# A change to a kernel

A Trainium2 kernel in raw Bass. Each change is traced through the code before it is run; then its result is given, and at the end why.

## The inputs

The reference program's inputs, by name, type and shape:

~~~text
x: float32 [32, 32, 128]
ctx_1024: float32 [32, 257, 128]
L0_xattn_wq: float32 [128, 128]
L0_xattn_bq: float32 [128]
L0_xattn_wk: float32 [128, 128]
L0_xattn_bk: float32 [128]
L0_xattn_wv: float32 [128, 128]
L0_xattn_bv: float32 [128]
L0_xattn_wo: float32 [128, 128]
L0_xattn_bo: float32 [128]
L0_attn_WA: float32 [128, 128]
L0_attn_WB: float32 [128, 128]
L0_attn_WAf: float32 [128, 128]
L0_attn_WBf: float32 [128, 128]
L0_attn_w1: float32 [1, 128]
L0_attn_w2: float32 [1, 128]
L0_attn_b: float32 [1]
L0_attn_Wc: float32 [1, 128]
L0_ffn_gate_kernel: float32 [128, 8]
L0_ffn_w0: float32 [8, 128, 512]
L0_ffn_w1: float32 [8, 128, 512]
L0_ffn_wo: float32 [8, 512, 128]
~~~

## The kernel

This version passes the check below. Parts that the changes do not touch are left out, as marked.

~~~python
from contextlib import ExitStack
import concourse.bass as bass
from concourse import mybir
F32 = mybir.dt.float32
BF16 = mybir.dt.bfloat16
I32 = mybir.dt.int32
U32 = mybir.dt.uint32
ALU = mybir.AluOpType
ACT = mybir.ActivationFunctionType
AX = mybir.AxisListType
B, SQ, D = 32, 32, 128
SKV = 257
KEYS = 256
H, HD = 16, 8
G, J = 4, 4
TOK = B * SQ
NT = TOK // 128
BPT = 128 // SQ
E, F, FC = 8, 512, 4
HALF = TOK // 2
TOPK = 2
SLOT_TILES = (TOPK * TOK + E * 127) // 128
SLOT_BUFS = 4
ROW = D + 2
EPS = 1e-5
Q_SCALE = float(HD) ** -0.5
W_Q, W_K, W_V, W_O, W_B, W_BF = (slice(n * D, (n + 1) * D) for n in range(6))
V_BQ, V_BK, V_W1, V_W2, V_B = (slice(n, n + 1) for n in range(5))
def build(nc, x, ctx_keys, ctx_last, weights, vectors, rows, gate, w01, wo, out):
    with ExitStack() as stack:
        def sb(name, shape, dt=F32):
            return stack.enter_context(nc.sbuf_tensor(name, shape, dt))
        def sem(name):
            return stack.enter_context(nc.semaphore(name))
        x_tok = sb("x_tok", [128, NT, D])
        x1_tok = sb("x1_tok", [128, NT, D])
        x2_tok = sb("x2_tok", [128, NT, D])
        w_sb = sb("w_sb", [128, 6 * D])
        vec_sb = sb("vec_sb", [128, 5])
        row_sb = sb("row_sb", [128, 2, D])
        gate_sb = sb("gate_sb", [128, E])
        last_sb = sb("last_sb", [128, B])
        last_rep = sb("last_rep", [128, B, SQ])
        ident = sb("ident", [128, 128])
        head_mask = sb("head_mask", [128, H])
        expert_no = sb("expert_no", [128, E])
        norm_tok = sb("norm_tok", [128, NT, D])
        norm_ft = sb("norm_ft", [128, TOK])
        stats = sb("stats", [128, NT, 6])
        mean_var = sb("mean_var", [128, NT, 2])
        var_eps = sb("var_eps", [128, NT])
        minus_half = sb("minus_half", [128, NT])
        rstd = sb("rstd", [128, NT])
        q_ft = sb("q_ft", [128, TOK])
        k_last = sb("k_last", [128, B])
        v_last = sb("v_last", [128, NT, D])
        ctx_sb = [sb(f"ctx_sb{n}", [128, KEYS]) for n in range(BPT)]
        k_sb = [sb(f"k_sb{n}", [128, SKV]) for n in range(2)]
        v_sb = [sb(f"v_sb{n}", [128, 2, D]) for n in range(2)]
        qbd_sb = [sb(f"qbd_sb{n}", [128, H, SQ]) for n in range(2)]
        neg_max = [sb(f"neg_max{n}", [128, G]) for n in range(2)]
        p_sb = [sb(f"p_sb{n}", [128, G, SKV]) for n in range(2)]
        pt_sb = [sb(f"pt_sb{n}", [128, 2, G * 128]) for n in range(2)]
        sum_last = sb("sum_last", [128, 2, B, G])
        sum_last_tok = sb("sum_last_tok", [128, 2, NT, H])
        r_sum = sb("r_sum", [128, NT, H])
# ... lines 67 to 79 left out
        before = sb("before", [128, 128], BF16)
# ... lines 81 to 106 left out
        table = nc.dram_tensor("table", (SLOT_TILES * 128, ROW), F32).ap()
        bank = [stack.enter_context(nc.psum_tensor(f"bank{n}", [128, 512], F32)) for n in range(8)]
        s_bank = bank[0:4]
        pt_bank = bank[4:6]
        kv_bank = bank[6]
        o_bank = bank[7]
        x_in, w_in, vec_in, row_in, gate_in, last_in = (
            sem(n) for n in ("x_in", "w_in", "vec_in", "row_in", "gate_in", "last_in"))
        ctx_in = [sem(f"ctx_in{n}") for n in range(BPT)]
        expert_in, table_cleared, rows_scattered, out_started = (
            sem(n) for n in ("expert_in", "table_cleared", "rows_scattered", "out_started"))
        slot_in = [sem(f"slot_in{n}") for n in range(SLOT_BUFS)]
        out_done = sem("out_done")
        kv_done, k_ready, k_last_ready, v_ready, qbd_ready = (
            sem(n) for n in ("kv_done", "k_ready", "k_last_ready", "v_ready", "qbd_ready"))
        scores_done, max_ready, probs_ready, pt_done, pt0_ready, pt1_ready = (
            sem(n) for n in ("scores_done", "max_ready", "probs_ready", "pt_done", "pt0_ready", "pt1_ready"))
        last_kept, pv_done, o_taken = (sem(n) for n in ("last_kept", "pv_done", "o_taken"))
        slot_turned, slot_ft_ready, gate_half_done, up_half_done, silu_ready, hid_ready = (
            sem(n) for n in ("slot_turned", "slot_ft_ready", "gate_half_done", "up_half_done",
                             "silu_ready", "hid_ready"))
        meta_kept = sem("meta_kept")
        hid_turned, hid_ft_ready, y_done, y_ready = (
            sem(n) for n in ("hid_turned", "hid_ft_ready", "y_done", "y_ready"))
# ... lines 131 to 135 left out
        pre_done, q_ready, v_last_ready, kl_ready = (
            sem(n) for n in ("pre_done", "q_ready", "v_last_ready", "kl_ready"))
# ... lines 138 to 145 left out
        block = stack.enter_context(nc.Block())
        def tile(t):
            return slice(t * 128, (t + 1) * 128)
        def slot_loads(s):
            return 16 * (s // SLOT_BUFS + 1)
        @block.sync
        def _(sp):
            sp.dma_start(x_tok[:], x.rearrange("(t p) d -> p t d", p=128)).then_inc(x_in, 16)
            sp.dma_start(w_sb[:], weights).then_inc(w_in, 16)
            sp.dma_start(vec_sb[:], vectors).then_inc(vec_in, 16)
            sp.dma_start(last_sb[:], ctx_last).then_inc(last_in, 16)
            for k in range(BPT):
# ... lines 158 to 161 left out
            sp.dma_start(table.rearrange("(s p) r -> p s r", p=128),
                         empty_row[:].unsqueeze(1).to_broadcast([128, SLOT_TILES, ROW])).then_inc(table_cleared, 16)
            sp.dma_start(w01_sb[:, 0, :, :], w01[0]).then_inc(expert_in, 16)
            sp.dma_start(wo_sb[:, 0, :, :], wo[0]).then_inc(expert_in, 16)
            with sp.Fori(1, B // BPT) as i:
                for k in range(BPT):
                    sp.wait_ge(kv_done, BPT * i + (k - BPT + 1))
                    sp.dma_start(ctx_sb[k][:], ctx_keys[:, BPT * i + k, :]).then_inc(ctx_in[k], 16)
                sp.dma_start(w01_sb[:, bass.ds(i, 1), :, :].rearrange("p e m f -> p (e m f)"),
                             w01[bass.ds(i, 1)].rearrange("e p m f -> p (e m f)")).then_inc(expert_in, 16)
                sp.dma_start(wo_sb[:, bass.ds(i, 1), :, :].rearrange("p e c d -> p (e c d)"),
                             wo[bass.ds(i, 1)].rearrange("e p c d -> p (e c d)")).then_inc(expert_in, 16)
            sp.wait_ge(x2_ready, 1)
            sp.dma_start(out.rearrange("(t p) d -> p t d", p=128), x2_tok[:]).then_inc(out_started, 16)
            sp.wait_ge(rows_scattered, 16 * TOPK * NT)
            for s in range(SLOT_TILES):
                if s >= SLOT_BUFS:
                    sp.wait_ge(slot_turned, s - SLOT_BUFS + 1)
                    sp.wait_ge(meta_kept, s - SLOT_BUFS + 1)
                sp.dma_start(slot_sb[s % SLOT_BUFS][:], table[tile(s), :]).then_inc(slot_in[s % SLOT_BUFS], 16)
            sp.wait_ge(out_done, 16 * SLOT_TILES)
        @block.gpsimd
        def _(pool):
            steps = [0]
            def own(ins):
                steps[0] += 1
                ins.then_inc(pool_step, 1)
                pool.wait_ge(pool_step, steps[0])
            def inverse_root(nth):
                pool.wait_ge(var_ready, nth)
                pool.tensor_tensor(rstd[:], var_eps[:], minus_half[:], ALU.pow).then_inc(rstd_ready, 1)
            own(pool.memset(minus_half[:], -0.5))
            inverse_root(1)
            own(pool.memset(ident[:], 0.0))
            pool.affine_select(out=ident[:], in_=ident[:], compare_op=ALU.not_equal, fill=1.0, base=0,
                               pattern=[[-1, 128]], channel_multiplier=1).then_inc(consts_ready, 1)
            own(pool.memset(head_mask[:], 1.0))
            own(pool.affine_select(out=head_mask[:], in_=head_mask[:], compare_op=ALU.is_ge, fill=0.0,
                                   base=0, pattern=[[-HD, H]], channel_multiplier=1))
            own(pool.affine_select(out=head_mask[:], in_=head_mask[:], compare_op=ALU.is_ge, fill=0.0,
                                   base=HD - 1, pattern=[[HD, H]], channel_multiplier=-1))
            pool.wait_ge(last_in, 16)
            pool.tensor_copy(last_rep[:], last_sb[:].unsqueeze(2).to_broadcast([128, B, SQ])
                             ).then_inc(last_rep_ready, 1)
            pool.iota(expert_no[:], [[1, E]], base=0, channel_multiplier=0,
                      allow_small_or_imprecise_dtypes=True).then_inc(consts_ready, 1)
            own(pool.memset(empty_row[:], 0.0))
            pool.memset(empty_row[:, D + 1:ROW], float(TOK)).then_inc(empty_ready, 1)
            pool.iota(rows_tok[:, :, :, D + 1], [[128, NT], [0, TOPK]], base=0, channel_multiplier=1,
                      allow_small_or_imprecise_dtypes=True).then_inc(consts_ready, 1)
            pool.iota(tile_starts[:], [[128, E]], base=0, channel_multiplier=0,
                      allow_small_or_imprecise_dtypes=True).then_inc(consts_ready, 1)
            pool.iota(tile_no[:], [[1, SLOT_TILES]], base=0, channel_multiplier=0,
                      allow_small_or_imprecise_dtypes=True).then_inc(consts_ready, 1)
            pool.memset(ones[:], 1.0).then_inc(consts_ready, 1)
            own(pool.memset(before[:], 1.0))
            own(pool.memset(expert_before[:], 1.0))
            pool.affine_select(out=before[:], in_=before[:], compare_op=ALU.is_gt, fill=0.0, base=0,
                               pattern=[[1, 128]], channel_multiplier=-1).then_inc(consts_ready, 1)
            pool.affine_select(out=expert_before[:], in_=expert_before[:], compare_op=ALU.is_gt, fill=0.0,
                               base=0, pattern=[[1, E], [-1, E]], channel_multiplier=0).then_inc(consts_ready, 1)
            pool.wait_ge(q_ready, 1)
            pool.wait_ge(kl_ready, 1)
            def batch(i, k, first=False):
                p = k % 2
                if not (first and k < 2):
                    pool.wait_ge(scores_done, G * BPT * i + G * (k - 1))
                pool.tensor_copy(k_sb[p][:, KEYS:SKV], k_last[:, bass.ds(BPT * i + k, 1)]
                                 ).then_inc(k_last_ready, 1)
                q = q_ft[:, bass.ds(SQ * BPT * i + SQ * k, SQ)].unsqueeze(1).to_broadcast([128, H, SQ])
                m = head_mask[:].unsqueeze(2).to_broadcast([128, H, SQ])
                pool.tensor_tensor(qbd_sb[p][:], q, m, ALU.mult).then_inc(qbd_ready, 1)
            def keep_last(i, k):
                pool.wait_ge(probs_ready, G * BPT * i + G * (k + 1))
                pool.tensor_copy(sum_last[:, 1, bass.ds(BPT * i + k, 1), :].rearrange("p a g -> p (a g)"),
                                 p_sb[k % 2][:, :, KEYS]).then_inc(last_kept, 1)
            batch(0, 0, True)
            batch(0, 1, True)
            for k in range(2, BPT):
                batch(0, k, True)
                keep_last(0, k - 2)
            with pool.Fori(1, B // BPT) as i:
                for k in range(BPT):
                    batch(i, k)
                    if k < 2:
# ... lines 247 to 253 left out
            pool.tensor_tensor(x1_tok[:], x_tok[:], row_sb[:, 1, :].unsqueeze(1).to_broadcast([128, NT, D]),
                               ALU.add).then_inc(xbo_ready, 1)
            inverse_root(2)
            u = norm_ft[:].rearrange("p (b q) -> p b q", q=SQ)
            pool.wait_ge(norm_ft_ready, 4)
            pool.tensor_copy(xf_ft[:, :, 0:1], u[:, :, 0:1]).then_inc(edges_ready, 1)
            pool.tensor_copy(xb_ft[:, :, SQ - 1:SQ], u[:, :, SQ - 1:SQ]).then_inc(edges_ready, 1)
            inverse_root(3)
            pool.wait_ge(normed, 3)
# ... lines 263 to 273 left out
            for s in range(SLOT_TILES):
# ... lines 275 to 279 left out
                pool.indirect_dma_start(
                    out, bass.IndirectOffsetOnAxis(y_tok[s % 2][:], 0), y_sb[s % 2][:], None,
                    bounds_check=last_token, oob_is_err=False, compute_op=ALU.add).then_inc(out_done, 16)
        @block.scalar
        def _(act):
            act.wait_ge(vec_in, 16)
            act.wait_ge(pre_done, 2)
            act.activation(k_last[:], kv_bank[:, 0:B], ACT.Identity, bias=vec_sb[:, V_BK]).then_inc(kl_ready, 1)
            for n in range(2):
                act.activation(v_last[:, 4 * n:4 * n + 4, :].rearrange("p t d -> p (t d)"), bank[2 + n][:],
                               ACT.Copy).then_inc(v_last_ready, 1)
            def keys_values(i, k, first=False):
                act.wait_ge(kv_done, BPT * i + (k + 1))
                if not (first and k < 2):
                    act.wait_ge(scores_done, G * BPT * i + G * (k - 1))
                act.activation(k_sb[k % 2][:, 0:KEYS], kv_bank[:, 0:KEYS], ACT.Identity,
                               bias=vec_sb[:, V_BK]).then_inc(k_ready, 1)
                if not (first and k < 2):
                    act.wait_ge(pv_done, BPT * i + (k - 1))
                act.activation(v_sb[k % 2][:].rearrange("p t d -> p (t d)"), kv_bank[:, KEYS:512],
                               ACT.Copy).then_inc(v_ready, 1)
            def softmax(i, k, first=False):
                p = k % 2
                if not (first and k < 2):
                    act.wait_ge(pt_done, 2 * BPT * i + 2 * (k - 1))
                    act.wait_ge(last_kept, BPT * i + (k - 1))
                for g in range(G):
                    act.wait_ge(max_ready, G * BPT * i + (G * k + g + 1))
                    act.activation(p_sb[p][:, g, :], s_bank[g][:, 0:SKV], ACT.Exp, bias=neg_max[p][:, g:g + 1],
                                   accum_out=sum_last[:, 0, bass.ds(BPT * i + k, 1), g]
                                   ).then_inc(probs_ready, 1)
            def turned(i, k, first=False):
                act.wait_ge(pt_done, 2 * BPT * i + 2 * (k + 1))
                if not (first and k < 2):
                    act.wait_ge(pv_done, BPT * i + (k - 1))
                act.activation(pt_sb[k % 2][:, 1, :], pt_bank[1][:], ACT.Copy).then_inc(pt1_ready, 1)
            def group(i, first=False, last=False):
                for k in range(BPT):
                    if first and k == 0:
                        keys_values(i, 0, True)
                    softmax(i, k, first)
                    if not (last and k == BPT - 1):
                        keys_values(i if k < BPT - 1 else i + 1, (k + 1) % BPT, first and k < BPT - 1)
                    turned(i, k, first)
            group(0, first=True)
            with act.Fori(1, B // BPT - 1) as i:
                group(i)
            group(B // BPT - 1, last=True)
            for n in range(2):
                act.wait_ge(att_turned, n + 1)
                act.activation(att_ft[:, n * HALF:(n + 1) * HALF], bank[4 + n][:], ACT.Copy).then_inc(att_ft_ready, 1)
            act.wait_ge(norm_turned, 4)
            act.activation(norm_ft[:, HALF:TOK], bank[5][:], ACT.Copy).then_inc(norm_ft_ready, 1)
            for n in range(2):
                act.wait_ge(mix_done, n + 1)
# ... lines 335 to 337 left out
            act.wait_ge(mix2_done, 1)
            act.activation(gamma[:], bank[6][:, 0:NT], ACT.Sigmoid, bias=vec_sb[:, V_B]).then_inc(gamma_ready, 1)
            act.wait_ge(norm_turned, 6)
            act.activation(norm_ft[:, HALF:TOK], bank[5][:], ACT.Copy).then_inc(norm_ft_ready, 1)
            act.wait_ge(top_ready, 1)
            for c in range(TOPK):
                act.activation(rows_tok[:, :, c, D], top_d[:], ACT.Sigmoid,
                               scale=1.0 - 2.0 * c).then_inc(top_w_ready, 1)
            def slot_features(s):
                act.wait_ge(slot_turned, s + 1)
                if s >= 2:
                    act.wait_ge(up_half_done, s - 1)
                act.activation(slot_ft[s % 2][:], bank[7][:, 0:128], ACT.Copy).then_inc(slot_ft_ready, 1)
# ... lines 351 to 359 left out
        def _(pe):
            def turn(src, dst_banks, count_sem):
                for n in range(2):
                    for t in range(4):
                        last = pe.transpose(dst_banks[n][:, tile(t)], src[:, 4 * n + t, :], ident[:])
                    last.then_inc(count_sem, 1)
# ... lines 366 to 369 left out
            for t in range(NT):
                last = pe.matmul(bank[2 + t // 4][:, tile(t % 4)],
                                 last_rep[:, BPT * t:BPT * (t + 1), :].rearrange("p b q -> p (b q)"),
                                 w_sb[:, W_V], start=True, stop=True)
            last.then_inc(pre_done, 2)
            pe.wait_ge(consts_ready, 1)
            pe.wait_ge(normed, 1)
            turn(norm_tok, bank[4:6], norm_turned)
            for n in range(2):
                pe.wait_ge(norm_ft_ready, n + 1)
                pe.matmul(bank[n][:], w_sb[:, W_Q], norm_ft[:, n * HALF:(n + 1) * HALF],
                          start=True, stop=True).then_inc(pre_done, 1)
            def keys_values(i, k, first=False):
                if first and k == 0:
                    pe.wait_ge(kl_ready, 1)
                else:
                    pe.wait_ge(k_ready, BPT * i + k)
                    pe.wait_ge(v_ready, BPT * i + k)
                pe.wait_ge(ctx_in[k], 16 * i + 16)
                pe.matmul(kv_bank[:, 0:KEYS], w_sb[:, W_K], ctx_sb[k][:], start=True, stop=True)
                for t in range(2):
                    last = pe.matmul(kv_bank[:, KEYS + 128 * t:KEYS + 128 * (t + 1)], ctx_sb[k][:, tile(t)],
                                     w_sb[:, W_V], start=True, stop=True)
                last.then_inc(kv_done, 1)
            def scores(i, k, first=False):
                pe.wait_ge(k_ready, BPT * i + (k + 1))
                pe.wait_ge(k_last_ready, BPT * i + (k + 1))
                pe.wait_ge(qbd_ready, BPT * i + (k + 1))
                for g in range(G):
                    if first and k == 0:
                        if g == 0:
                            pe.wait_ge(q_ready, 1)
                            pe.wait_ge(v_last_ready, 2)
                    else:
                        pe.wait_ge(probs_ready, G * BPT * i + (G * (k - 1) + g + 1))
                    pe.matmul(s_bank[g][:, 0:SKV],
                              qbd_sb[k % 2][:, J * g:J * (g + 1), :].rearrange("p h q -> p (h q)"),
                              k_sb[k % 2][:], start=True, stop=True).then_inc(scores_done, 1)
            def turn_probs(i, k, first=False):
                pe.wait_ge(probs_ready, G * BPT * i + G * (k + 1))
                for t in range(2):
                    if not (first and k == 0):
                        pe.wait_ge((pt0_ready, pt1_ready)[t], BPT * i + k)
                    for g in range(G):
                        last = pe.transpose(pt_bank[t][:, tile(g)], p_sb[k % 2][:, g, tile(t)], ident[:])
                    last.then_inc(pt_done, 1)
            def weigh_values(i, k, first=False):
                pe.wait_ge(v_ready, BPT * i + (k + 1))
                pe.wait_ge(pt0_ready, BPT * i + (k + 1))
                pe.wait_ge(pt1_ready, BPT * i + (k + 1))
                if not (first and k == 0):
                    pe.wait_ge(o_taken, BPT * i + k)
                for g in range(G):
                    for t in range(2):
                        last = pe.matmul(o_bank[:, tile(g)], pt_sb[k % 2][:, t, tile(g)], v_sb[k % 2][:, t, :],
                                         start=(t == 0), stop=(t == 1))
                last.then_inc(pv_done, 1)
            def group(i, first=False, last=False):
                for k in range(BPT):
                    more = not (last and k == BPT - 1)
                    after = (i, k + 1) if k < BPT - 1 else (i + 1, 0)
                    turn_probs(i, k, first)
                    if more:
                        scores(*after)
                    weigh_values(i, k, first)
                    if more and not (last and k == BPT - 2):
                        keys_values(*((i, k + 2) if k < BPT - 2 else (i + 1, k - 2)))
            keys_values(0, 0, True)
            scores(0, 0, True)
            keys_values(0, 1)
            group(0, first=True)
            with pe.Fori(1, B // BPT - 1) as i:
                group(i)
            group(B // BPT - 1, last=True)
            pe.wait_ge(att_ready, 1)
            turn(att_tok, bank[4:6], att_turned)
# ... lines 446 to 454 left out
            for m in range(2):
                for n in range(2):
                    pe.matmul(bank[2 * m + n][:], w_sb[:, (W_B, W_BF)[m]], norm_ft[:, n * HALF:(n + 1) * HALF],
                              start=True, stop=True).then_inc(mix_done, 1)
            pe.wait_ge(xf_ready, 2)
            pe.wait_ge(s_ready, 1)
# ... lines 461 to 491 left out
            def turn_slots(s):
                pe.wait_ge(slot_in[s % SLOT_BUFS], slot_loads(s))
                if s >= 1:
                    pe.wait_ge(slot_ft_ready, s)
                pe.transpose(bank[7][:, 0:128], slot_sb[s % SLOT_BUFS][:, 0:D], ident[:]).then_inc(slot_turned, 1)
            def half_hidden(s, m):
                if m == 0:
                    pe.wait_ge(slot_ft_ready, s + 1)
                if s >= 2:
                    pe.wait_ge((silu_ready, hid_ready)[m], s - 1)
                pe.matmul(bank[2 * m + s % 2][:], slot_ft[s % 2][:],
                          w01_sb[:, bass.ds(expert[s], 1), m, :].rearrange("p e f -> p (e f)"),
                          start=True, stop=True).then_inc((gate_half_done, up_half_done)[m], 1)
            def turn_hidden(s):
                pe.wait_ge(hid_ready, s + 1)
                if s >= 1:
                    pe.wait_ge(hid_ft_ready, s)
                for c in range(FC):
                    last = pe.transpose(bank[4][:, tile(c)], hid_sb[s % 2][:, tile(c)], ident[:])
                last.then_inc(hid_turned, 1)
            def project(s):
                pe.wait_ge(hid_ft_ready, s + 1)
                if s >= 1:
                    pe.wait_ge(y_ready, s)
                for c in range(FC):
                    last = pe.matmul(bank[5][:, 0:D], hid_ft[s % 2][:, c, :],
                                     wo_sb[:, bass.ds(expert[s], 1), c, :].rearrange("p e d -> p (e d)"),
                                     start=(c == 0), stop=(c == FC - 1))
                last.then_inc(y_done, 1)
# ... lines 521 to 537 left out
        def _(dve):
            steps = [0]
            def own(ins):
                steps[0] += 1
                ins.then_inc(dve_step, 1)
                dve.wait_ge(dve_step, steps[0])
            def layer_norm(src, nth, dst):
# ... lines 545 to 549 left out
                own(last)
                dve.tensor_scalar(var_eps[:], mean_var[:, :, 1], EPS, None, ALU.add).then_inc(var_ready, 1)
                dve.wait_ge(rstd_ready, nth)
                for t in range(NT):
                    last = dve.tensor_scalar(dst[:, t, :], src[:, t, :], mean_var[:, t, 0:1],
                                             rstd[:, t:t + 1], ALU.subtract, ALU.mult)
                last.then_inc(normed, 1)
            dve.wait_ge(x_in, 16)
            layer_norm(x_tok, 1, norm_tok)
            for n in range(2):
                dve.wait_ge(norm_turned, n + 1)
                dve.tensor_copy(norm_ft[:, n * HALF:(n + 1) * HALF], bank[4 + n][:]).then_inc(norm_ft_ready, 1)
            dve.wait_ge(vec_in, 16)
            for n in range(2):
                dve.wait_ge(pre_done, 3 + n)
                last = dve.tensor_scalar(q_ft[:, n * HALF:(n + 1) * HALF], bank[n][:], vec_sb[:, V_BQ], Q_SCALE,
                                         ALU.add, ALU.mult)
            last.then_inc(q_ready, 1)
            def maxima(i, k):
                for g in range(G):
                    dve.wait_ge(scores_done, G * BPT * i + (G * k + g + 1))
                    dve.tensor_reduce(neg_max[k % 2][:, g:g + 1], s_bank[g][:, 0:SKV], AX.X, ALU.max,
                                      negate=True).then_inc(max_ready, 1)
            def turned(i, k, first=False):
                dve.wait_ge(pt_done, 2 * BPT * i + (2 * k + 1))
                if not (first and k < 2):
                    dve.wait_ge(pv_done, BPT * i + (k - 1))
                dve.tensor_copy(pt_sb[k % 2][:, 0, :], pt_bank[0][:]).then_inc(pt0_ready, 1)
            def take_output(i, k):
                dve.wait_ge(pv_done, BPT * i + (k + 1))
                for j in range(J):
                    src = diagonal(o_bank, j)
                    dst = att_tok[SQ * k:SQ * (k + 1), bass.ds(i, 1), :].rearrange(
                        "p t (g j d) -> p (t g) j d", g=G, j=J)[:, :, j, :]
                    last = dve.tensor_copy(dst, src)
                last.then_inc(o_taken, 1)
            def diagonal(tensor, j):
                ap = tensor[SQ * j:SQ * (j + 1), HD * j:HD * (j + 1)].copy()
                (row, p), (one, d) = ap.ap
                return bass.AP(ap.tensor, ap.offset, [[row, p], [128 + J * HD, G], [one, d]])
            def group(i, first=False, last=False):
                for k in range(BPT):
                    if first and k == 0:
                        maxima(0, 0)
                    turned(i, k, first)
                    if not (last and k == BPT - 1):
                        maxima(*((i, k + 1) if k < BPT - 1 else (i + 1, 0)))
                    take_output(i, k)
            group(0, first=True)
            with dve.Fori(1, B // BPT - 1) as i:
                group(i)
            group(B // BPT - 1, last=True)
            dve.wait_ge(last_kept, B)
            for j in range(J):
# ... lines 604 to 612 left out
            vl = v_last[:].rearrange("p t (h d) -> p t h d", d=HD)
            dve.wait_ge(v_last_ready, 2)
            own(dve.reciprocal(r_sum[:], sum_last_tok[:, 0, :, :]))
            own(dve.tensor_tensor(vl, vl, sum_last_tok[:, 1, :, :].unsqueeze(3).to_broadcast(heads), ALU.mult))
# ... lines 617 to 619 left out
            dve.tensor_tensor(att_tok[:], att_tok[:], row_sb[:, 0, :].unsqueeze(1).to_broadcast([128, NT, D]),
                              ALU.add).then_inc(att_ready, 1)
            dve.wait_ge(xbo_ready, 1)
            dve.wait_ge(wo_done, 1)
# ... lines 624 to 628 left out
            dve.wait_ge(norm_turned, 3)
            dve.tensor_copy(norm_ft[:, 0:HALF], bank[4][:]).then_inc(norm_ft_ready, 1)
            for n in range(2):
                dve.wait_ge(mix_done, 3 + n)
# ... lines 633 to 637 left out
            dve.tensor_tensor(s_ft[:].rearrange("p (b q) -> p b q", q=SQ), xf_ft[:], xb_ft[:],
                              ALU.add).then_inc(s_ready, 1)
            dve.wait_ge(gamma_ready, 1)
            dve.wait_ge(mix2_done, 2)
# ... lines 642 to 650 left out
            own(last)
            dve.tensor_tensor(x2_tok[:], x2_tok[:], x1_tok[:], ALU.add).then_inc(x2_ready, 1)
            dve.wait_ge(x2_ready, 1)
            layer_norm(x2_tok, 3, rows_tok[:, :, 0, 0:D])
            dve.wait_ge(norm_turned, 5)
            dve.tensor_copy(norm_ft[:, 0:HALF], bank[4][:]).then_inc(norm_ft_ready, 1)
            dve.wait_ge(logits_done, 1)
            own(dve.tensor_copy(logits[:].rearrange("p t e -> p (t e)"), bank[7][:, 0:NT * E]))
            for t in range(NT):
                last = dve.max(top[:, t, :], logits[:, t, :])
            own(last)
            dve.tensor_tensor(top_d[:], top[:, :, 0], top[:, :, 1], ALU.subtract).then_inc(top_ready, 1)
            for t in range(NT):
                last = dve.max_index(top_at[:, t, :], top[:, t, :], logits[:, t, :])
# ... lines 665 to 671 left out
            own(last)
            dve.tensor_tensor(chosen[:], pick[:, 0, :, :], pick[:, 1, :, :], ALU.add).then_inc(chosen_ready, 1)
            ee = [128, E, E]
            dve.wait_ge(ranks_done, 2)
# ... lines 676 to 695 left out
            def keep_meta(s):
                dve.wait_ge(slot_in[s % SLOT_BUFS], slot_loads(s))
                dve.tensor_copy(slot_meta[:, s, :], slot_sb[s % SLOT_BUFS][:, D:ROW]).then_inc(meta_kept, 1)
            def hidden_features(s):
                dve.wait_ge(hid_turned, s + 1)
                if s >= 2:
                    dve.wait_ge(y_done, s - 1)
                dve.tensor_copy(hid_ft[s % 2][:].rearrange("p c r -> p (c r)"), bank[4][:]).then_inc(hid_ft_ready, 1)
            def weigh_output(s):
                dve.wait_ge(y_done, s + 1)
                dve.wait_ge(meta_kept, s + 1)
                if s >= 2:
                    dve.wait_ge(out_done, 16 * (s - 1))
                dve.tensor_copy(y_tok[s % 2][:], slot_meta[:, s, 1:2])
                dve.tensor_scalar(y_sb[s % 2][:], bank[5][:, 0:D], slot_meta[:, s, 0:1], None,
                                  ALU.mult).then_inc(y_ready, 1)
            keep_meta(0)
            for s in range(SLOT_TILES):
# ... lines 714 to 721 left out
                dve.tensor_tensor(hid_sb[s % 2][:], silu_sb[s % 2][:], bank[2 + s % 2][:],
                                  ALU.mult).then_inc(hid_ready, 1)
                if s >= 1:
                    weigh_output(s - 1)
            hidden_features(SLOT_TILES - 1)
            weigh_output(SLOT_TILES - 1)
def kernel(**inputs):
    import numpy as np
    import concourse.bacc as bacc
    from concourse.bass_utils import run_bass_kernel_spmd
    a = {name: np.asarray(value) for name, value in inputs.items()}
    ctx = a["ctx_1024"].transpose(2, 0, 1)
    arrays = {
        "x": a["x"].reshape(TOK, D),
        "ctx_keys": ctx[:, :, 0:KEYS],
        "ctx_last": ctx[:, :, KEYS],
        "weights": np.concatenate([a["L0_xattn_wq"].T, a["L0_xattn_wk"].T, a["L0_xattn_wv"].T,
                                   a["L0_xattn_wo"].T, a["L0_attn_WB"].T, a["L0_attn_WBf"].T], axis=1),
        "vectors": np.stack([a["L0_xattn_bq"], a["L0_xattn_bk"], a["L0_attn_w1"][0], a["L0_attn_w2"][0],
                             np.broadcast_to(a["L0_attn_b"], (D,))], axis=1),
        "rows": np.stack([a["L0_xattn_bv"], a["L0_xattn_bo"]]),
        "gate": a["L0_ffn_gate_kernel"],
        "w01": np.stack([a["L0_ffn_w0"], a["L0_ffn_w1"]], axis=2),
        "wo": a["L0_ffn_wo"].reshape(E, FC, 128, D).transpose(0, 2, 1, 3),
    }
    arrays = {name: np.ascontiguousarray(value) for name, value in arrays.items()}
    nc = bacc.Bacc("TRN2", target_bir_lowering=False, num_devices=1)
    args = [nc.dram_tensor(name, v.shape, mybir.dt.from_np(v.dtype), kind="ExternalInput").ap()
            for name, v in arrays.items()]
    out = nc.dram_tensor("out", (TOK, D), F32, kind="ExternalOutput").ap()
# ... lines 752 to 755 left out
~~~

## The check

Each version is built for the chip and then run in the instruction-level simulator with its race detector on. The run must end, and the outputs must be finite and agree with the reference within bounds. A version can fail by a data race, a semaphore race, a deadlock, NaN or inf, wrong values, a read of memory that it has not written, or a refusal by the build. The simulator fills memory that was never written with NaN and refuses most reads of bytes that still belong to an earlier tile.

## Change 1, to the kernel above

~~~diff
--- before.py
+++ after.py
@@ -2,6 +2,7 @@
 import concourse.bass as bass
 from concourse import mybir
 F32 = mybir.dt.float32
+F32R = mybir.dt.float32r
 BF16 = mybir.dt.bfloat16
 I32 = mybir.dt.int32
 U32 = mybir.dt.uint32
@@ -10,6 +11,8 @@
 AX = mybir.AxisListType
 B, SQ, D = 32, 32, 128
 SKV = 257
+SKP = 258
+HF = D // 2
 KEYS = 256
 H, HD = 16, 8
 G, J = 4, 4
@@ -24,8 +27,8 @@
 ROW = D + 2
 EPS = 1e-5
 Q_SCALE = float(HD) ** -0.5
-W_Q, W_K, W_V, W_O, W_B, W_BF = (slice(n * D, (n + 1) * D) for n in range(6))
-V_BQ, V_BK, V_W1, V_W2, V_B = (slice(n, n + 1) for n in range(5))
+W_Q0, W_Q1, W_K, W_V, W_O, W_B, W_BF = (slice(n * D, (n + 1) * D) for n in range(7))
+V_BQ0, V_BQ1, V_BK, V_W1, V_W2, V_B = (slice(n, n + 1) for n in range(6))
 def build(nc, x, ctx_keys, ctx_last, weights, vectors, rows, gate, w01, wo, out):
     with ExitStack() as stack:
         def sb(name, shape, dt=F32):
@@ -35,14 +38,14 @@
         x_tok = sb("x_tok", [128, NT, D])
         x1_tok = sb("x1_tok", [128, NT, D])
         x2_tok = sb("x2_tok", [128, NT, D])
-        w_sb = sb("w_sb", [128, 6 * D])
-        vec_sb = sb("vec_sb", [128, 5])
+        w_sb = sb("w_sb", [128, 7 * D])
+        vec_sb = sb("vec_sb", [128, 6])
         row_sb = sb("row_sb", [128, 2, D])
         gate_sb = sb("gate_sb", [128, E])
         last_sb = sb("last_sb", [128, B])
         last_rep = sb("last_rep", [128, B, SQ])
         ident = sb("ident", [128, 128])
-        head_mask = sb("head_mask", [128, H])
+        head_mask = sb("head_mask", [128, H // 2])
         expert_no = sb("expert_no", [128, E])
         norm_tok = sb("norm_tok", [128, NT, D])
         norm_ft = sb("norm_ft", [128, TOK])
@@ -51,13 +54,17 @@
         var_eps = sb("var_eps", [128, NT])
         minus_half = sb("minus_half", [128, NT])
         rstd = sb("rstd", [128, NT])
-        q_ft = sb("q_ft", [128, TOK])
+        q_twice = sb("q_twice", [128, 2, TOK])
+        q_now = [sb(f"q_now{n}", [128, 2, SQ]) for n in range(2)]
+        q_parts = [sb(f"q_parts{n}", [128, 2, 2, SQ], F32R) for n in range(2)]
         k_last = sb("k_last", [128, B])
+        k_last_split = sb("k_last_split", [128, 2, B, 2], F32R)
         v_last = sb("v_last", [128, NT, D])
         ctx_sb = [sb(f"ctx_sb{n}", [128, KEYS]) for n in range(BPT)]
-        k_sb = [sb(f"k_sb{n}", [128, SKV]) for n in range(2)]
-        v_sb = [sb(f"v_sb{n}", [128, 2, D]) for n in range(2)]
-        qbd_sb = [sb(f"qbd_sb{n}", [128, H, SQ]) for n in range(2)]
+        k_sb = [sb(f"k_sb{n}", [128, KEYS]) for n in range(2)]
+        k_split = [sb(f"k_split{n}", [128, 2, SKP], F32R) for n in range(2)]
+        v_sb = [sb(f"v_sb{n}", [128, 2, D]) for n in range(BPT)]
+        qbd_sb = [sb(f"qbd_sb{n}", [128, 4, H // 2, SQ], F32R) for n in range(2)]
         neg_max = [sb(f"neg_max{n}", [128, G]) for n in range(2)]
         p_sb = [sb(f"p_sb{n}", [128, G, SKV]) for n in range(2)]
         pt_sb = [sb(f"pt_sb{n}", [128, 2, G * 128]) for n in range(2)]
@@ -117,8 +124,9 @@
             sem(n) for n in ("expert_in", "table_cleared", "rows_scattered", "out_started"))
         slot_in = [sem(f"slot_in{n}") for n in range(SLOT_BUFS)]
         out_done = sem("out_done")
-        kv_done, k_ready, k_last_ready, v_ready, qbd_ready = (
-            sem(n) for n in ("kv_done", "k_ready", "k_last_ready", "v_ready", "qbd_ready"))
+        kv_done, k_ready, kl_split_ready, k_last_ready, v_ready, q_parts_ready, qbd_ready = (
+            sem(n) for n in ("kv_done", "k_ready", "kl_split_ready", "k_last_ready", "v_ready", "q_parts_ready", "qbd_ready"))
+        k_high_ready, k_split_ready = sem("k_high_ready"), sem("k_split_ready")
         scores_done, max_ready, probs_ready, pt_done, pt0_ready, pt1_ready = (
             sem(n) for n in ("scores_done", "max_ready", "probs_ready", "pt_done", "pt0_ready", "pt1_ready"))
         last_kept, pv_done, o_taken = (sem(n) for n in ("last_kept", "pv_done", "o_taken"))
@@ -196,10 +204,12 @@
             pool.affine_select(out=ident[:], in_=ident[:], compare_op=ALU.not_equal, fill=1.0, base=0,
                                pattern=[[-1, 128]], channel_multiplier=1).then_inc(consts_ready, 1)
             own(pool.memset(head_mask[:], 1.0))
-            own(pool.affine_select(out=head_mask[:], in_=head_mask[:], compare_op=ALU.is_ge, fill=0.0,
-                                   base=0, pattern=[[-HD, H]], channel_multiplier=1))
-            own(pool.affine_select(out=head_mask[:], in_=head_mask[:], compare_op=ALU.is_ge, fill=0.0,
-                                   base=HD - 1, pattern=[[HD, H]], channel_multiplier=-1))
+            for h in range(2):
+                rows_h = head_mask[HF * h:HF * (h + 1), :]
+                own(pool.affine_select(out=rows_h, in_=rows_h, compare_op=ALU.is_ge, fill=0.0,
+                                       base=0, pattern=[[-HD, H // 2]], channel_multiplier=1))
+                own(pool.affine_select(out=rows_h, in_=rows_h, compare_op=ALU.is_ge, fill=0.0,
+                                       base=HD - 1, pattern=[[HD, H // 2]], channel_multiplier=-1))
             pool.wait_ge(last_in, 16)
             pool.tensor_copy(last_rep[:], last_sb[:].unsqueeze(2).to_broadcast([128, B, SQ])
                              ).then_inc(last_rep_ready, 1)
@@ -221,22 +231,32 @@
             pool.affine_select(out=expert_before[:], in_=expert_before[:], compare_op=ALU.is_gt, fill=0.0,
                                base=0, pattern=[[1, E], [-1, E]], channel_multiplier=0).then_inc(consts_ready, 1)
             pool.wait_ge(q_ready, 1)
-            pool.wait_ge(kl_ready, 1)
+            pool.wait_ge(kl_split_ready, 1)
             def batch(i, k, first=False):
                 p = k % 2
                 if not (first and k < 2):
                     pool.wait_ge(scores_done, G * BPT * i + G * (k - 1))
-                pool.tensor_copy(k_sb[p][:, KEYS:SKV], k_last[:, bass.ds(BPT * i + k, 1)]
-                                 ).then_inc(k_last_ready, 1)
-                q = q_ft[:, bass.ds(SQ * BPT * i + SQ * k, SQ)].unsqueeze(1).to_broadcast([128, H, SQ])
-                m = head_mask[:].unsqueeze(2).to_broadcast([128, H, SQ])
-                pool.tensor_tensor(qbd_sb[p][:], q, m, ALU.mult).then_inc(qbd_ready, 1)
+                q = q_twice[:, :, bass.ds(SQ * BPT * i + SQ * k, SQ)]
+                pool.tensor_copy(q_now[p][:], q)
+                pool.tensor_copy(q_parts[p][:, 0, :, :], q).then_inc(q_parts_ready, 1)
+                pool.wait_ge(q_parts_ready, 2 * BPT * i + (2 * k + 1))
+                pool.tensor_tensor(q_parts[p][:, 1, :, :], q_now[p][:], q_parts[p][:, 0, :, :], ALU.subtract
+                                   ).then_inc(q_parts_ready, 1)
+                pool.wait_ge(q_parts_ready, 2 * BPT * i + (2 * k + 2))
+                shape = [128, 4, H // 2, SQ]
+                pool.tensor_tensor(qbd_sb[p][:],
+                                   q_parts[p][:].rearrange("p s h q -> p (s h) q").unsqueeze(2).to_broadcast(shape),
+                                   head_mask[:].unsqueeze(1).unsqueeze(3).to_broadcast(shape),
+                                   ALU.mult).then_inc(qbd_ready, 1)
+                pool.tensor_copy(k_split[p][:, :, KEYS:SKP], k_last_split[:, :, bass.ds(BPT * i + k, 1), :]
+                                 .rearrange("p h a n -> p h (a n)")).then_inc(k_last_ready, 1)
             def keep_last(i, k):
                 pool.wait_ge(probs_ready, G * BPT * i + G * (k + 1))
                 pool.tensor_copy(sum_last[:, 1, bass.ds(BPT * i + k, 1), :].rearrange("p a g -> p (a g)"),
                                  p_sb[k % 2][:, :, KEYS]).then_inc(last_kept, 1)
             batch(0, 0, True)
             batch(0, 1, True)
+            pool.wait_ge(q_ready, 2)
             for k in range(2, BPT):
                 batch(0, k, True)
                 keep_last(0, k - 2)
@@ -291,12 +311,12 @@
             def keys_values(i, k, first=False):
                 act.wait_ge(kv_done, BPT * i + (k + 1))
                 if not (first and k < 2):
-                    act.wait_ge(scores_done, G * BPT * i + G * (k - 1))
+                    act.wait_ge(k_split_ready, BPT * i + (k - 1))
                 act.activation(k_sb[k % 2][:, 0:KEYS], kv_bank[:, 0:KEYS], ACT.Identity,
                                bias=vec_sb[:, V_BK]).then_inc(k_ready, 1)
-                if not (first and k < 2):
-                    act.wait_ge(pv_done, BPT * i + (k - 1))
-                act.activation(v_sb[k % 2][:].rearrange("p t d -> p (t d)"), kv_bank[:, KEYS:512],
+                if not first:
+                    act.wait_ge(pv_done, BPT * i + (k - BPT + 1))
+                act.activation(v_sb[k][:].rearrange("p t d -> p (t d)"), kv_bank[:, KEYS:512],
                                ACT.Copy).then_inc(v_ready, 1)
             def softmax(i, k, first=False):
                 p = k % 2
@@ -317,9 +337,12 @@
                 for k in range(BPT):
                     if first and k == 0:
                         keys_values(i, 0, True)
+                        keys_values(i, 1, True)
                     softmax(i, k, first)
-                    if not (last and k == BPT - 1):
-                        keys_values(i if k < BPT - 1 else i + 1, (k + 1) % BPT, first and k < BPT - 1)
+                    if k < 2:
+                        keys_values(i, k + 2, first)
+                    elif not last:
+                        keys_values(i + 1, k - 2)
                     turned(i, k, first)
             group(0, first=True)
             with act.Fori(1, B // BPT - 1) as i:
@@ -377,8 +400,11 @@
             turn(norm_tok, bank[4:6], norm_turned)
             for n in range(2):
                 pe.wait_ge(norm_ft_ready, n + 1)
-                pe.matmul(bank[n][:], w_sb[:, W_Q], norm_ft[:, n * HALF:(n + 1) * HALF],
-                          start=True, stop=True).then_inc(pre_done, 1)
+                if n == 1:
+                    pe.wait_ge(v_last_ready, 2)
+                for h in range(2):
+                    pe.matmul(bank[2 * n + h][:], w_sb[:, (W_Q0, W_Q1)[h]], norm_ft[:, n * HALF:(n + 1) * HALF],
+                              start=True, stop=True).then_inc(pre_done, 1)
             def keys_values(i, k, first=False):
                 if first and k == 0:
                     pe.wait_ge(kl_ready, 1)
@@ -392,19 +418,21 @@
                                      w_sb[:, W_V], start=True, stop=True)
                 last.then_inc(kv_done, 1)
             def scores(i, k, first=False):
-                pe.wait_ge(k_ready, BPT * i + (k + 1))
+                pe.wait_ge(k_split_ready, BPT * i + (k + 1))
                 pe.wait_ge(k_last_ready, BPT * i + (k + 1))
                 pe.wait_ge(qbd_ready, BPT * i + (k + 1))
                 for g in range(G):
                     if first and k == 0:
                         if g == 0:
-                            pe.wait_ge(q_ready, 1)
-                            pe.wait_ge(v_last_ready, 2)
+                            pe.wait_ge(q_ready, 2)
                     else:
                         pe.wait_ge(probs_ready, G * BPT * i + (G * (k - 1) + g + 1))
-                    pe.matmul(s_bank[g][:, 0:SKV],
-                              qbd_sb[k % 2][:, J * g:J * (g + 1), :].rearrange("p h q -> p (h q)"),
-                              k_sb[k % 2][:], start=True, stop=True).then_inc(scores_done, 1)
+                    half, heads = g // 2, slice(J * (g % 2), J * (g % 2 + 1))
+                    for part in range(2):
+                        last = pe.matmul(s_bank[g][:, 0:SKP],
+                                         qbd_sb[k % 2][:, 2 * part + half, heads, :].rearrange("p h q -> p (h q)"),
+                                         k_split[k % 2][:, half, :], start=(part == 0), stop=(part == 1))
+                    last.then_inc(scores_done, 1)
             def turn_probs(i, k, first=False):
                 pe.wait_ge(probs_ready, G * BPT * i + G * (k + 1))
                 for t in range(2):
@@ -421,7 +449,7 @@
                     pe.wait_ge(o_taken, BPT * i + k)
                 for g in range(G):
                     for t in range(2):
-                        last = pe.matmul(o_bank[:, tile(g)], pt_sb[k % 2][:, t, tile(g)], v_sb[k % 2][:, t, :],
+                        last = pe.matmul(o_bank[:, tile(g)], pt_sb[k % 2][:, t, tile(g)], v_sb[k][:, t, :],
                                          start=(t == 0), stop=(t == 1))
                 last.then_inc(pv_done, 1)
             def group(i, first=False, last=False):
@@ -432,11 +460,14 @@
                     if more:
                         scores(*after)
                     weigh_values(i, k, first)
-                    if more and not (last and k == BPT - 2):
-                        keys_values(*((i, k + 2) if k < BPT - 2 else (i + 1, k - 2)))
+                    if k == 0:
+                        keys_values(i, 3)
+                    elif not last:
+                        keys_values(i + 1, k - 1)
             keys_values(0, 0, True)
+            keys_values(0, 1)
             scores(0, 0, True)
-            keys_values(0, 1)
+            keys_values(0, 2)
             group(0, first=True)
             with pe.Fori(1, B // BPT - 1) as i:
                 group(i)
@@ -559,12 +590,36 @@
             for n in range(2):
                 dve.wait_ge(norm_turned, n + 1)
                 dve.tensor_copy(norm_ft[:, n * HALF:(n + 1) * HALF], bank[4 + n][:]).then_inc(norm_ft_ready, 1)
+            dve.wait_ge(kl_ready, 1)
+            halves = [(slice(HF * h, HF * (h + 1)), slice(HF * (1 - h), HF * (2 - h))) for h in range(2)]
+            dve.tensor_copy(k_last_split[:, :, :, 1], k_last[:].unsqueeze(1).to_broadcast([128, 2, B]))
+            for h, (half, _) in enumerate(halves):
+                last = dve.tensor_copy(k_last_split[half, h, :, 0], k_last[half, :])
+            own(last)
+            for h, (half, other) in enumerate(halves):
+                last = dve.tensor_tensor(k_last_split[other, h, :, 0], k_last[half, :],
+                                         k_last_split[half, h, :, 0], ALU.subtract)
+            last.then_inc(kl_split_ready, 1)
             dve.wait_ge(vec_in, 16)
             for n in range(2):
-                dve.wait_ge(pre_done, 3 + n)
-                last = dve.tensor_scalar(q_ft[:, n * HALF:(n + 1) * HALF], bank[n][:], vec_sb[:, V_BQ], Q_SCALE,
-                                         ALU.add, ALU.mult)
-            last.then_inc(q_ready, 1)
+                for h in range(2):
+                    dve.wait_ge(pre_done, 3 + 2 * n + h)
+                    last = dve.tensor_scalar(q_twice[:, h, n * HALF:(n + 1) * HALF], bank[2 * n + h][:],
+                                             vec_sb[:, (V_BQ0, V_BQ1)[h]], Q_SCALE, ALU.add, ALU.mult)
+                last.then_inc(q_ready, 1)
+            def split_keys(i, k, first=False):
+                p = k % 2
+                dve.wait_ge(k_ready, BPT * i + (k + 1))
+                if not (first and k < 2):
+                    dve.wait_ge(scores_done, G * BPT * i + G * (k - 1))
+                for h, (half, _) in enumerate(halves):
+                    last = dve.tensor_copy(k_split[p][half, h, 0:KEYS], k_sb[p][half, :])
+                last.then_inc(k_high_ready, 1)
+                dve.wait_ge(k_high_ready, BPT * i + (k + 1))
+                for h, (half, other) in enumerate(halves):
+                    last = dve.tensor_tensor(k_split[p][other, h, 0:KEYS], k_sb[p][half, :], k_split[p][half, h, 0:KEYS],
+                                             ALU.subtract)
+                last.then_inc(k_split_ready, 1)
             def maxima(i, k):
                 for g in range(G):
                     dve.wait_ge(scores_done, G * BPT * i + (G * k + g + 1))
@@ -590,10 +645,16 @@
             def group(i, first=False, last=False):
                 for k in range(BPT):
                     if first and k == 0:
+                        split_keys(0, 0, True)
                         maxima(0, 0)
+                        split_keys(0, 1, True)
                     turned(i, k, first)
                     if not (last and k == BPT - 1):
                         maxima(*((i, k + 1) if k < BPT - 1 else (i + 1, 0)))
+                    if k < 2:
+                        split_keys(i, k + 2, first)
+                    elif not last:
+                        split_keys(i + 1, k - 2)
                     take_output(i, k)
             group(0, first=True)
             with dve.Fori(1, B // BPT - 1) as i:
@@ -731,13 +792,14 @@
     from concourse.bass_utils import run_bass_kernel_spmd
     a = {name: np.asarray(value) for name, value in inputs.items()}
     ctx = a["ctx_1024"].transpose(2, 0, 1)
+    wq, bq = a["L0_xattn_wq"].T, a["L0_xattn_bq"]
     arrays = {
         "x": a["x"].reshape(TOK, D),
         "ctx_keys": ctx[:, :, 0:KEYS],
         "ctx_last": ctx[:, :, KEYS],
-        "weights": np.concatenate([a["L0_xattn_wq"].T, a["L0_xattn_wk"].T, a["L0_xattn_wv"].T,
+        "weights": np.concatenate([wq[:, 0:HF], wq[:, 0:HF], wq[:, HF:D], wq[:, HF:D], a["L0_xattn_wk"].T, a["L0_xattn_wv"].T,
                                    a["L0_xattn_wo"].T, a["L0_attn_WB"].T, a["L0_attn_WBf"].T], axis=1),
-        "vectors": np.stack([a["L0_xattn_bq"], a["L0_xattn_bk"], a["L0_attn_w1"][0], a["L0_attn_w2"][0],
+        "vectors": np.stack([np.tile(bq[0:HF], 2), np.tile(bq[HF:D], 2), a["L0_xattn_bk"], a["L0_attn_w1"][0], a["L0_attn_w2"][0],
                              np.broadcast_to(a["L0_attn_b"], (D,))], axis=1),
         "rows": np.stack([a["L0_xattn_bv"], a["L0_xattn_bo"]]),
         "gate": a["L0_ffn_gate_kernel"],
~~~

### Trace

1. The diff in order.
- Constants: F32R, `SKP = 258`, `HF = 64`; seven weight slices, six vector slices.
- SBUF: `w_sb`, `vec_sb` wider; `head_mask` [128, 8]; `q_twice`, `q_now`, `q_parts`, `k_last_split`, `k_split` new; `k_sb` 256 wide; `v_sb` four buffers; `qbd_sb` [128, 4, 8, 32] F32R.
- Semaphores: `kl_split_ready`, `q_parts_ready`, `k_high_ready`, `k_split_ready` added.
- Pool: mask per partition half; `batch` splits q and copies the split last key; second `q_ready` wait.
- ACT: `keys_values` waits changed and run one batch earlier.
- PE: four Q matmuls on banks 0 to 3; two F32R matmuls per score bank; `keys_values` earlier.
- DVE: k_last split, four q evacuations, `split_keys`.
- Host: duplicated halves of wq and bq.

2. Host layout. Four 64-column pieces of wq plus five blocks of 128 give 7*128 columns, matching `w_sb`. W_Q0 yields features 0..63 on partitions 0..63 and again on 64..127; W_Q1 does that for 64..127. `np.tile(bq[0:HF], 2)` agrees, and six stacked vectors match `vec_sb`.

3. Prologue counts. The V matmuls end with `then_inc(pre_done, 2)`, and ACT waits for 2. The Q matmuls raise it to 3, 4, 5, 6; DVE waits for `3 + 2 * n + h`, the same numbers. For n=1 the outputs are banks 2 and 3, which ACT still reads into `v_last`. Could PE overwrite them? `pe.wait_ge(v_last_ready, 2)` stands before n=1, so both reads are over. `scores(0,0)` reuses all four banks after `q_ready` 2, incremented after the last evacuation of each n. DVE's new `kl_ready` wait depends on ACT, which needs only `vec_in` and `pre_done` 2; PE has `norm_ft_ready` 2 already. No loop of waits arises.

4. First readers of q. `batch(0,0)` and `batch(0,1)` read columns 0..63 of both h, inside 0..511. `q_ready` reaches 1 after n=0, h=1. The wait for 2 comes before k=2, well before column 512 is needed at batch 16.

5. Mask. `rows_h` starts at partition 0 or 64, and the conditions are p - 8h >= 0 and 7 - p + 8h >= 0. Counted from the operand's first partition, both halves give head p//8, which suits the duplicated q. If the channel number were absolute, the second half would be all zero. The Trainium skill does not say which; the code plainly relies on the relative count. This stays a small open risk, of kind F. The `own` wrapper orders each select behind the former.

6. Last-key split. Column 1 of `k_last_split` gets k_last in every row, so the pad is finite. High parts go to `[half, h, :, 0]`, then `own(last)`, then low parts to `[other, h, :, 0]`. h=0 writes rows 0..63 then 64..127; h=1 the reverse. All bytes are written before `kl_split_ready`, which Pool awaits. Each subtraction has both inputs in the same rows, so the two-quadrant hazard that the Trainium skill's VectorE page describes is absent.

7. Pool `batch`. `q_now` is written with no increment; is it complete when subtracted? The skill's GPSIMD page says consecutive instructions are no barrier between cores, but each core starts an instruction after finishing its share of the previous one, and an instruction completes only when all eight are done. The q_parts copy comes after and its count `2 * BPT * i + (2 * k + 1)` is awaited: 1 at j=0, 9 at i=1,k=0, 63 at the last. The subtraction makes the count even, and `2k+2` is awaited before the mask product. Only Pool increments it. At j=2 the buffers of j=0 return; `scores_done` 4 implies `qbd_ready` 1, hence the q_parts read is over. The same wait protects `qbd_sb` and columns 256:258 of `k_split`.

8. Shapes. The (s h) view is [128, 4, 32], broadcast to [128, 4, 8, 32]; the mask becomes [128, 1, 8, 1] and broadcasts likewise. That is three free dims, like the existing `heads` product. The last-key copy is [128, 2, 2] to [128, 2, 2]. The matmul has a 128x128 stationary operand and 258 moving columns, 1032 bytes in a 2048-byte bank. Both operands are F32R, produced by F32R-typed writes.

9. Arithmetic. PE picks `2 * part + half`, matching s*2+h. For g=3: half 1, heads 4..7, thus absolute 12..15. `k_split[:, 1, :]` holds high k[64:128] in rows 64..127 and low in rows 0..63; duplicated q gives q*(high+low). The two parts add q's high and low under start then stop. Precision returns near fp32. Column 257 is written but not read by `0:SKV`.

10. `k_sb` reuse. With j = 4i+k, ACT writes `k_sb[j%2]` after `k_split_ready` j-1, meaning batch j-2 was split. At j=2 that is 1; at j=31 it is 30. `k_split_ready` comes from the last subtraction, and the copies before it are already behind `k_high_ready`. `split_keys` waits `scores_done` 4(j-1), so PE has read batch j-2. Its columns 0:256 do not touch Pool's 256:258.

11. `v_sb` now has four buffers. The writer awaits `pv_done` j-3, so weigh j-4 is over: 1 at j=4, 28 at j=31. Group 0 needs none. PE reads `v_sb[k]` after `v_ready` j+1.

12. PE order and kv_bank. PE runs kv 0, 1, scores 0, kv 2; group step j=0 ends with kv 3, j=1 with kv 4, and so on. The last group issues kv(7,3) at k=0 and no more: 32 in all. Each kv j after kv 0 waits k_ready j and v_ready j, so ACT has emptied kv_bank. `sp` reloads ctx k at `kv_done` 4i+k-3, the former reader of that buffer; kv 4 gets its load after count 1.

13. Deadlock test at the start. ACT: kv 0, kv 1, softmax 0, kv 2, turned 0. DVE: split 0, maxima 0, split 1, turned 0, maxima 1, split 2, take 0. PE kv 1 needs k_ready 1; scores 0 needs split 0; kv 2 needs k_ready 2, given before softmax 0. ACT kv 2 needs `kv_done` 3 and split 0. Scores 1 needs split 1, which follows maxima 0. Everything advances.

14. Middle trip, step j. PE: turn j, scores j+1 (split j+1 done in DVE step j-1), weigh j, kv j+3. ACT: softmax j, kv j+2 (PE issued it after weigh j-1), turned j. DVE: turned j, maxima j+1, split j+2 (k_ready from ACT kv j+2), take j. Does weigh j wait on take j? No, on `o_taken` j, from take j-1. At the last group, ACT and DVE run only k<2 for batches 30 and 31, matching PE's 32. No cycle.

15. Space. Growth is about 17 KiB per partition: q_twice +4, qbd +4, k_split 4, v_sb 2, the rest small. The full sum includes omitted lines; the printed large buffers leave ample room.

16. Weighing. No race, missing write or cyclic wait was found. The riskiest new access is the refill of `k_split`, closed by `dve.wait_ge(scores_done, G * BPT * i + G * (k - 1))`, with Pool's equal wait beside it. What remains is the partition origin of `affine_select` and the handling of F32R writes by Pool, neither shown faulty. The forecast is a pass.

Verdict before the run: it passes the check (chance of passing: 79 in 100).

### Result

The version passed the check.

## Why change 1 passed

A near version failed with a data race:

~~~text
RaceCondition: Serialization hazard (Pool instruction with Q7 core 4 reading SBUF partitions 64-79 then Pool instruction with Q7 core 0 reading SBUF partitions 64-79): the earlier instruction is Pool instruction #31 and engine Pool is only synchronized with Pool instructions through #29 when the current instruction issues; two Q7 cores both reading, or both writing, the same 16 SBUF partitions at the same time can corrupt data and hang the Pool engine (seen on trn2 hardware). Make the Pool engine wait for the earlier instruction's completion before it issues the current one.
Earlier instruction:
[cut]
~~~

From that version to this one (the hunks that bear on the fault; 3 others are left out):

~~~diff
--- before.py
+++ after.py
@@ -249,11 +249,6 @@
                                    head_mask[:].unsqueeze(1).unsqueeze(3).to_broadcast(shape),
                                    ALU.mult).then_inc(qbd_ready, 1)
-                pool.wait_ge(k_ready, BPT * i + (k + 1))
                 pool.tensor_copy(k_split[p][:, :, KEYS:SKP], k_last_split[:, :, bass.ds(BPT * i + k, 1), :]
-                                 .rearrange("p h a n -> p h (a n)"))
-                for h in range(2):
-                    half = slice(HF * h, HF * (h + 1))
-                    last = pool.tensor_copy(k_split[p][half, h, 0:KEYS], k_sb[p][half, :])
-                last.then_inc(k_high_ready, 1)
+                                 .rearrange("p h a n -> p h (a n)")).then_inc(k_last_ready, 1)
             def keep_last(i, k):
                 pool.wait_ge(probs_ready, G * BPT * i + G * (k + 1))
@@ -612,9 +608,14 @@
                                              vec_sb[:, (V_BQ0, V_BQ1)[h]], Q_SCALE, ALU.add, ALU.mult)
                 last.then_inc(q_ready, 1)
-            def low_keys(i, k):
+            def split_keys(i, k, first=False):
                 p = k % 2
+                dve.wait_ge(k_ready, BPT * i + (k + 1))
+                if not (first and k < 2):
+                    dve.wait_ge(scores_done, G * BPT * i + G * (k - 1))
+                for h, (half, _) in enumerate(halves):
+                    last = dve.tensor_copy(k_split[p][half, h, 0:KEYS], k_sb[p][half, :])
+                last.then_inc(k_high_ready, 1)
                 dve.wait_ge(k_high_ready, BPT * i + (k + 1))
-                for h in range(2):
-                    half, other = slice(HF * h, HF * (h + 1)), slice(HF * (1 - h), HF * (2 - h))
+                for h, (half, other) in enumerate(halves):
                     last = dve.tensor_tensor(k_split[p][other, h, 0:KEYS], k_sb[p][half, :], k_split[p][half, h, 0:KEYS],
                                              ALU.subtract)
~~~

The easiest place to break was Pool work on half the partitions. The settled rule counts a Pool instruction's Q7 cores from its operand's start partition, and the message gives the hazard: two cores reading or writing the same 16 partitions with no wait between.

In the near version Pool ran `pool.tensor_copy(k_split[p][half, h, 0:KEYS], k_sb[p][half, :])`. With h=1 it starts at partition 64, so core 0 reads 64-79. The full-width copy from `k_last_split`, just before the two half copies, starts at 0, so its core 4 reads 64-79. The last wait on Pool's own work before both, on `q_parts_ready`, reaches only through the subtraction; the wait on `k_ready` after it is for ACT's work. The gap from #29 to #31 fits subtraction, mask product, last-key copy, so #31 is likely that copy. The message's instruction listing is cut.

The passing version moves the half copies to DVE in `split_keys`. Every Pool instruction left in `batch` starts at partition 0, so each core keeps its own 16 partitions. The half-partition `affine_select` calls on `rows_h` remain on Pool, but each is inside `own`, as is the memset before them, and `pool.wait_ge(pool_step, steps[0])` completes each before the next issues. PE waits for the last-key columns through `k_last_ready` and for columns 0:256 through `k_split_ready`.

The trace in hindsight. The forecast was right. Steps 5 and 7 decide it in part: step 5 notes that `own` orders the selects, and step 7 notes that Pool instructions are no barrier between cores. Neither asks which core serves partition 64 when an operand starts there, which is the risk the near version met. The pass settles step 5's doubt in the simulator: with an absolute channel number the second half of the mask would be zero, so the count is relative to the operand. It also settles that the build accepts F32R written by Pool. Step 8's comparison with the `heads` product rests on a left-out line. Nothing here was run on a chip.

To carry over. When a change gives Pool an operand that starts above partition 0, recount its Q7 cores from that start and check for a completion wait between it and neighbouring Pool instructions that reach the same 16 partitions through other cores.
